# A change to a kernel

A Trainium2 kernel in raw Bass. Each change is traced through the code before it is run; then its result is given, and at the end why.

## The inputs

From the reference program:

~~~python
kernel_name = 'mk_seq_postln_d1_jaxref_r8_6734e9'
~~~

The reference program's inputs, by name, type and shape:

~~~text
L0_attn_x: float32 [8, 256, 128]
L0_attn_Wq: float32 [128, 128]
L0_attn_bq: float32 [128]
L0_attn_Wk: float32 [128, 8]
L0_attn_bk: float32 [8]
L0_attn_Wv: float32 [128, 8]
L0_attn_bv: float32 [8]
L0_attn_Wo: float32 [128, 128]
L0_attn_bo: float32 [128]
L0_ffn_g1: float32 [128]
L0_ffn_g2: float32 [128]
L0_ffn_wq: float32 [128, 1024]
L0_ffn_wk: float32 [128, 256]
L0_ffn_wv: float32 [128, 256]
L0_ffn_wo: float32 [1024, 128]
L0_ffn_router_w: float32 [128, 8]
L0_ffn_router_b: float32 [8]
L0_ffn_w1: float32 [8, 128, 256]
L0_ffn_w2: float32 [8, 128, 256]
L0_ffn_w3: float32 [8, 256, 128]
~~~

## The kernel

This version passes the check below. Parts that the changes do not touch are left out, as marked.

~~~python
from contextlib import ExitStack
import numpy as np
import concourse.bass as bass
from concourse import mybir
F32 = mybir.dt.float32
F32R = mybir.dt.float32r
BF16 = mybir.dt.bfloat16
ALU = mybir.AluOpType
ACT = mybir.ActivationFunctionType
AX = mybir.AxisListType
P = 128
NB, T, C = 8, 256, 128
NT = T // P
NTILES = NB * NT
H = 16
DA = C // H
DB = 64
HKV = 4
G = H // HKV
E, HID = 8, 256
CAP = NB * T // E
# ... lines 22 to 35 stand in the diff
BLOCKS = {DIAG0: (0, 0), OFF: (0, 1), DIAG1: (1, 1)}
CHUNKS = [(DIAG0, 0), (DIAG0, 1), (OFF, 0), (DIAG1, 0), (OFF, 1), (DIAG1, 1)]
KINDS_A = [DIAG0, OFF, DIAG1]
CHUNKS_A = [(kind, half) for kind in KINDS_A for half in range(2)]
NCH = len(CHUNKS)
ORDER = [("TA", "tv0"), ("TA", "tv1"), ("MA", "am0"), ("MA", "am1"), ("MB", "bm0"), ("MB", "bm1"),
# ... lines 42 to 48 left out
         ("PA", "qkv"), ("TB", "xfT"), ("SA", "av0"), ("PB", "r00"), ("PB", "r01"), ("PB", "r02"), ("TB", "lg"),
         ("PB", "r10"), ("PB", "r11"), ("PB", "r12"), ("SA", "av1"),
# ... lines 51 to 59 stand in the diff
    def __init__(self, banks):
        self.banks, self.at = banks, {}
        for step in range(FIRST, NB):
            for stage, name in ORDER:
# ... lines 64 to 79 stand in the diff
        return self.at[step, name] % self.banks
    def full(self, step, name):
# ... lines 82 to 84 left out
RING = Ring(4)
# ... lines 86 to 96 left out
    sb = np.concatenate([-np.sin(ang), np.sin(ang)], -1)
# ... lines 98 to 103 left out
    before = np.tile(np.tri(E, k=-1, dtype=np.float32).reshape(1, -1), (P, 1))
# ... lines 105 to 116 left out
CF_ID, CF_ROT, CF_IOTA, CF_DOWN, CF_ONES = 0, P, P + ROT, P + ROT + E, P + ROT + 2 * E
# ... lines 118 to 125 left out
E_A, E_B = len(CHUNKS_A), len(CHUNKS)
RG = P // 4
NROW = 3 * DA
# ... lines 129 to 132 left out
def build(nc, x, Wq, bq, Wk, bk, Wv, bv, Wo, bo, g1, g2, wq, wk, wv, wo, router_w, router_b,
          w1, w2, w3, cf, cb, out):
    with ExitStack() as ctx:
        inv_dram = nc.dram_tensor("inv_dram", (2 * H, P), F32, kind="Internal").ap()
        xs_dram = nc.dram_tensor("xs_dram", (ROWS + NB * T, C), F32, kind="Internal").ap()
        ys_dram = [nc.dram_tensor(f"ys_dram{i}", (P * n + 1, C), F32, kind="Internal").ap()
                   for i, n in enumerate(COUNT)]
        def rows(dram, lo, hi):
            return dram[P * lo:P * hi, :].rearrange("(t p) c -> p t c", p=P)
        def sb(name, shape, dt=F32):
            return ctx.enter_context(nc.sbuf_tensor(name, shape, dt))
        def psum(name, shape):
            return ctx.enter_context(nc.psum_tensor(name, shape, F32))
        def sem(name):
            return ctx.enter_context(nc.semaphore(name))
        ps_st = psum("ps_st", [P, 2, 2, 512])
        ps_r = psum("ps_r", [P, RING.banks, 512])
# ... lines 150 to 157 left out
        down = cft[:, CF_DOWN:CF_DOWN + E]
        spare = cft[:, CF_SPARE:CF_SPARE + NTILES]
        full_tiles = cft[:, CF_FULL:CF_FULL + 4]
        before = cft[:, CF_BEFORE:CF_BEFORE + E * E].rearrange("p (e f) -> p e f", e=E)
# ... lines 162 to 181 left out
        xf_all = x_all
# ... lines 183 to 210 left out
        vb = [sb(f"vb{u}", [P, NT, HKV, DB]) for u in range(2)]
        pvb = [sb(f"pvb{u}", [P, HKV // 2, NT, 512]) for u in range(2)]
        smb = sb("smb", [P, NT, 512])
# ... lines 214 to 226 left out
        ysb = flat_q[:, COUNT[0] * C:COUNT[0] * C + 4 * C].rearrange("p (a t c) -> p a t c", a=2, c=C)
# ... lines 228 to 234 left out
        oT = sb("oT", [P, HKV // 2, NT, G, P])
# ... lines 236 to 240 left out
        xf = sb("xf", [P, NT, C])
        xfT = sb("xfT", [P, T])
# ... lines 243 to 259 left out
        chosen = sb("chosen", [P, NTILES, E], BF16)
        over = late[:, 832:832 + 4 * E].rearrange("p (e j) -> p e j", e=E)
        pref = late[:, 864:864 + E * E].rearrange("p (e f) -> p e f", e=E)
        ended = late[:, 928:928 + COUNT[0] * E]
# ... lines 264 to 269 stand in the diff
        carrier = sb("carrier", [P, 1])
        map_in, share_in, keep_in = sem("map_in"), sem("share_in"), sem("keep_in")
        ch_in = sem("ch_in")
# ... lines 273 to 275 left out
        prod_e = sem("prod_e")
        hid_in = sem("hid_in")
# ... lines 278 to 284 stand in the diff
        wb_in = sem("wb_in")
        w12_in, w3_in = sem("w12_in"), sem("w3_in")
# ... lines 287 to 291 left out
        free = [sem(f"free{b}") for b in range(RING.banks)]
        sc_a, sc_b = sem("sc_a"), sem("sc_b")
        probs_a, probs_b = sem("probs_a"), sem("probs_b")
# ... lines 295 to 307 left out
        b_dma = sem("b_dma")
        inv_in = sem("inv_in")
        oT_in = sem("oT_in")
# ... lines 311 to 315 left out
        z_in = sem("z_in")
# ... lines 317 to 330 left out
        def emptied(eng, s, name):
            eng.wait_ge(free[RING.bank(s, name)], RING.freed(s, name) + 1)
# ... lines 333 to 337 left out
        def _(sp):
# ... lines 339 to 356 left out
            def divisors(s):
# ... lines 358 to 360 left out
                for b in range(2):
                    nc.sync.dma_start(oT[DB * b:DB * (b + 1)].rearrange("p k t g c -> p (k t g c)"),
                                      inv_dram[H * b:H * (b + 1), :].rearrange("(o h) c -> o (h c)", o=1)
                                      .broadcast_to([DB, H * P])) \
                        .then_inc(b_dma, 16)
            def row_of_max_a(s, t):
                emptied(sp, s, f"nm{t}")
                rows = qta[NROW::RG, :, P * t:P * (t + 1)]
                nc.sync.dma_start(rows.bitcast(F32), nega[t][:, :].bitcast(F32)).then_inc(r_dma[t], 16)
            for s in range(FIRST, NB):
                on = stages(s)
                if s + AHEAD["TA"] == NB:
                    sp.wait_ge(x1_in, NB)
# ... lines 374 to 391 left out
            sp.wait_ge(oT_in, 1 + NB - 1)
            nc.sync.dma_start(w3s, w3.rearrange("e (k p) c -> p e k c", p=P)).then_inc(w3_in, 16)
# ... lines 394 to 406 stand in the diff
                                  z_all[:, lo:hi, :]).then_inc(out_dma, 16)
            sp.wait_ge(out_dma, 16 * len(FINAL))
        @block.gpsimd
        def _(pool):
# ... lines 411 to 413 left out
            nc.gpsimd.memset(oT[:, 0, 0, 0, 0:1], 0.0).then_inc(oT_in, 1)
# ... lines 415 to 421 left out
            for u in range(2):
                ins = nc.gpsimd.memset(va[u][:, :, DA:DA + 1], 1.0)
            ins.then_inc(prep, 1)
            pool.wait_ge(c_in, C_IN)
            nc.gpsimd.tensor_copy(nrow[:, :, :].rearrange("p h (t c) -> p (h t) c", t=NT),
                                  kmask.unsqueeze(1).broadcast_to([P, H * NT, P])).then_inc(prep, 1)
# ... lines 428 to 440 left out
            def add_rotary(s, t):
                for i in range(3):
                    emptied(pool, s, f"p{t}{i}")
                    w = 512 if i < 2 else HKV * DB
                    part = qkr[:, t, 512 * i:512 * i + w]
                    nc.gpsimd.tensor_tensor(part, part, prod[:, (3 * t + i) % 2, 0:w], ALU.add).then_inc(add_in, 1)
            def scatter(i, lo, hi, src):
                pool.wait_ge(sc_in, i + 1)
                pool.wait_ge(z_dma, 48)
                for k in range(lo, hi):
                    nc.gpsimd.indirect_dma_start(xs_dram[:, :], bass.IndirectOffsetOnAxis(sidx[:, k:k + 1], 0),
                                                 src[:, k - lo, :], None).then_inc(sc_dma, 16)
            def keep_inputs(lo, hi, src):
                for k in range(lo, hi):
                    ins = nc.gpsimd.tensor_tensor(src[:, k - lo, :], src[:, k - lo, :],
                                                  wx[:, k:k + 1].broadcast_to([P, C]), ALU.mult)
                ins.then_inc(keep_in, 1)
            def gather(k, i, f):
                nc.gpsimd.indirect_dma_start(yg[i][:, k - PASSES[i][0], :], None, ys_dram[i][:, :],
# ... lines 460 to 466 stand in the diff
                            oT[:, k], pvb[1 - u][:, k, :, :].rearrange("p t (g c) -> p t g c", g=G), oT[:, k], ALU.mult)
                    ins.then_inc(oT_in, 1)
# ... lines 469 to 477 left out
                if "PB" in on:
                    pool.wait_ge(add_in, 6 * (s + 2) + 6)
                    if "SB" in on:
                        pool.wait_ge(full, RING.full(s, "sm1"))
# ... lines 482 to 486 left out
                if "TB" in on:
                    pool.wait_ge(xf_in, m + 1)
                    nc.gpsimd.tensor_copy(xf_all[:, NT * m:NT * (m + 1), :], xf[:, :, :]).then_inc(xfa_in, 1)
            lo, hi = PASSES[0]
            pool.wait_ge(sc_dma, 16 * (hi - lo))
            pool.wait_ge(share_in, 1)
# ... lines 493 to 515 stand in the diff
        def _(pe):
            order = iter(RING.at)
            def fill(s, name):
                assert next(order) == (s, name)
                b, f = RING.bank(s, name), RING.freed(s, name)
                if f > 0:
                    pe.wait_ge(free[b], f)
# ... lines 523 to 545 left out
            def scores_a(s, c):
                n = s + AHEAD["SA"]
                kind = KINDS_A[c]
                kt, qt = BLOCKS[kind]
# ... lines 550 to 557 left out
                for a in range(4):
                    rows = slice(RG * a, RG * a + NROW + 1)
# ... lines 560 to 632 left out
            def project_out(s):
                for t in range(NT):
                    o = fill(s, f"bo{t}")
                    if t == 0:
                        pe.wait_ge(oT_in, 1 + s)
# ... lines 638 to 655 left out
            def counts(part):
                lo, hi = PARTS[part]
                pe.wait_ge(oh_in, part + 1)
                fill(NB - (part == 0), f"cnt{part}")
                o = counted(part)
                nc.tensor.matmul(o, tri, oh_b[:, :, lo:hi, :], start=True, stop=False, skip_group_check=True)
                for i in range(hi - 1):
                    first = max(lo, i + 1)
                    mm = nc.tensor.matmul(o[:, :, first - lo:, :], cbt[:, CB_ONES:CB_ONES + P],
                                          oh_b[:, :, i, :].unsqueeze(2).broadcast_to([P, 2, hi - first, E]),
                                          start=False, stop=i == hi - 2, skip_group_check=True)
# ... lines 667 to 673 stand in the diff
                                 skip_group_check=True)
                for k in range(lo, hi):
                    mm = nc.tensor.matmul(o[:, k - lo + 1:, :], cbt[:, CB_ONES:CB_ONES + P],
                                          chosen[:, k, :].unsqueeze(1).broadcast_to([P, hi - k, E]),
# ... lines 678 to 683 stand in the diff
                    for j, kind in enumerate(blocks):
                        for b in range(2):
# ... lines 686 to 690 left out
            def scores(s, pair):
# ... lines 692 to 696 left out
                for c, o in zip(chunks, banks):
                    kind, half = CHUNKS[c]
                    kt, qt = BLOCKS[kind]
                    if c < 2:
                        pe.wait_ge(probs_a, E_A * min(s + AHEAD["SA"] - 1, NB - 1) + (E_A - 1 + c))
                    if s or c > 1:
                        pe.wait_ge(probs_b, E_B * s + (c - 1))
# ... lines 704 to 707 left out
                for c, o in zip(chunks, banks):
                    kind, half = CHUNKS[c]
                    kt, qt = BLOCKS[kind]
                    kk, qq = slice(P * kt, P * (kt + 1)), slice(P * qt, P * (qt + 1))
                    for kl, ql in ((False, False), (True, False), (False, True)):
                        for b in range(2):
                            rows = slice(DB * b, DB * (b + 1))
# ... lines 715 to 735 left out
            def values(s, i):
                if "SB" not in stages(s):
                    return
                qt, pair = i // 2, i % 2
                o = fill(s, f"bv{i}")
                pe.wait_ge(probs_b, s * E_B + (1, 2, 4, NCH)[i])
                blocks = [(DIAG0, 0)] if qt == 0 else [(OFF, 0), (DIAG1, 1)]
                for j, (kind, kt) in enumerate(blocks):
                    for b in range(2):
                        hk = 2 * pair + b
                        mm = nc.tensor.matmul(o[DB * b:DB * (b + 1), :], vb[s % 2][:, kt, hk, :],
                                              pt_b(kind)[:, G * hk:G * (hk + 1), :], start=j == 0,
                                              stop=j == len(blocks) - 1, tile_position=(0, DB * b))
                mm.then_inc(full, 1)
            def weights(s, qt):
                if "SB" not in stages(s):
                    return
                if s == NB - 1:
                    wide_weights(s, qt)
                    return
                o = fill(s, f"sm{qt}")
                blocks = [DIAG0] if qt == 0 else [OFF, DIAG1]
                for j, kind in enumerate(blocks):
                    for hk in range(HKV):
                        mm = nc.tensor.matmul(o[RG * hk:RG * (hk + 1), :], ones_f[:, 0:RG],
                                              pt_b(kind)[:, G * hk:G * (hk + 1), :], start=j == 0,
                                              stop=j == len(blocks) - 1, tile_position=(0, RG * hk))
                mm.then_inc(full, 1)
# ... lines 764 to 778 left out
            def step(s):
# ... lines 780 to 801 left out
                if s == NB - 1:
                    counts(0)
                maxima_a(s, 2, 4)
                if "TA" in on:
                    project_out_a(s)
# ... lines 807 to 818 stand in the diff
                if "PB" in on:
                    pe.wait_ge(xn_in, s + AHEAD["PB"] + 1)
                    turn_x(s, "bx", xn)
                if "TB" in on:
                    project_out(s)
                maxima_a(s, 8, 10)
# ... lines 825 to 832 stand in the diff
                if "PB" in on:
                    project(s, 1)
# ... lines 835 to 863 left out
            def turn_slots(n, i, g):
                for k, (lo, hi) in enumerate(CHUNKS_X[i]):
                    if lo <= g[0] < hi:
                        pe.wait_ge(xe_in[i][k], 16)
                o = fill(NB, f"xg{n}")
                for t, tile in enumerate(g):
# ... lines 870 to 878 stand in the diff
                    expert.update(zip(tiles, at))
            def up(n, i, g):
                emptied(pe, NB, f"xg{n}")
                if n > 1:
                    pe.wait_ge(prod_e, n - 1)
                for t, tile in enumerate(g):
                    mm = nc.tensor.matmul(ps_st[:, n % 2, t, :], xgT[n % 2][:, P * t:P * (t + 1)],
                                          w12_flat[:, bass.ds(expert[tile] * 2, 2 * HID)], start=True, stop=True)
                mm.then_inc(up_full, 1)
            def turn_hidden(n, g):
                pe.wait_ge(hid_in, n + 1)
                o = fill(NB, f"ht{n}").rearrange("p (t k c) -> p t k c", t=2, k=HK)
                for t in range(len(g)):
                    for k in range(HK):
                        mm = nc.tensor.transpose(o[:, t, k, :], hid[:, n % 2, t, P * k:P * (k + 1)], ident)
                mm.then_inc(full, 1)
            def down(n, g):
                emptied(pe, NB, f"ht{n}")
                o = fill(NB, f"dn{n}")
                for t, tile in enumerate(g):
                    at = expert.pop(tile)
                    for k in range(HK):
# ... lines 901 to 910 stand in the diff
                        project_out(NB)
                    if name == "xfT":
                        turn_tokens(NB)
                    if name == "lg":
                        logits(NB)
# ... lines 916 to 942 stand in the diff
                nc.vector.tensor_tensor(root.a[:, :], root.r0[:, :], root.r0[:, :], ALU.mult).then_inc(chain, 1)
# ... lines 944 to 946 left out
                nc.vector.tensor_scalar(root.a[:, :], root.a[:, :], -0.5, 1.5, ALU.mult, ALU.add).then_inc(chain, 1)
# ... lines 948 to 950 left out
            def mean_square(src, root, chain, at, var):
                for t in range(NT):
                    nc.vector.tensor_tensor_reduce(junk[:, t, :], src[:, t, :], src[:, t, :], 1.0, 0.0, ALU.mult,
                                                   ALU.add, root.ss[:, t:t + 1]).then_inc(chain, 1)
# ... lines 955 to 958 left out
            def reduce_rows(s, name, lo, hi, heads_of):
                for i in range(lo, hi):
                    b = filled(dve, s, f"{name}{i}")
                    nc.vector.tensor_reduce(heads_of(i), ps_r[:, b, :].rearrange("p (h k) -> p h k", h=4 if i < 4 else 2),
                                            AX.X, ALU.max).then_inc(free[b], 1)
# ... lines 964 to 975 left out
            def rotate_a(s):
# ... lines 977 to 986 left out
                half = DA // 2
# ... lines 988 to 1025 left out
            def layernorm_a(s):
# ... lines 1027 to 1029 left out
                for t in range(NT):
                    ins = nc.vector.tensor_scalar(x1_all[:, NT * m + t, :], y_a[:, t, :], mv[:, t, 0:1],
# ... lines 1032 to 1034 left out
            def rotate(s, t):
                n = s + AHEAD["PB"]
                for i in range(3):
# ... lines 1038 to 1044 left out
                    half = DB // 2
# ... lines 1046 to 1057 left out
            def split(s, t):
                u, n = s % 2, s + AHEAD["PB"]
                for i in range(3):
# ... lines 1061 to 1064 left out
                    if i < 2:
                        ins = nc.vector.tensor_tensor(qlo[u][:, 4 * i:4 * i + 4, cols], src,
                                                      qhi[u][:, 4 * i:4 * i + 4, cols].bitcast(F32), ALU.subtract)
                    else:
                        for k in range(2):
                            half = slice(DB * k, DB * (k + 1))
                            ins = nc.vector.tensor_tensor(klo[u][half, :, cols], src[half, 0:2],
                                                          kdiag[u][half, :, k, cols].bitcast(F32), ALU.subtract)
                    ins.then_inc(free[b], 1)
            def invert(s):
                dve.wait_ge(s_dma, 32 * s)
                nc.vector.reciprocal(sums[:, :], sums[:, :]).then_inc(inv_sb, 1)
            def step(s):
# ... lines 1078 to 1087 left out
                if s == NB - 1:
                    first_choices(0)
                    admit(0)
# ... lines 1091 to 1097 stand in the diff
                maxima(s, 2, 4)
                if "TA" in on:
# ... lines 1100 to 1105 left out
                if "PB" in on:
                    dve.wait_ge(r0_p, n + 1)
                    newton(root_p, chain_p, CHAIN_B * n + 2)
                    for t in range(NT):
                        ins = nc.vector.scalar_tensor_tensor(xn[:, t, :], x1[:, t, :], root_p.r[:, t:t + 1],
                                                             g1b[:, :], ALU.mult, ALU.mult)
                    ins.then_inc(xn_in, 1)
# ... lines 1113 to 1121 left out
                if "TB" in on:
# ... lines 1123 to 1126 left out
                    for t in range(NT):
                        ins = nc.vector.scalar_tensor_tensor(xf[:, t, :], y[:, t, :], root_t.r[:, t:t + 1],
                                                             g2b[:, :], ALU.mult, ALU.mult)
                    ins.then_inc(xf_in, 1)
# ... lines 1131 to 1135 left out
                    rotate_a(s)
                if "PB" in on:
                    split(s, 0)
                if s == NB - 1:
                    divide_values(s, 0)
                if "TB" in on:
                    take_logits(s, m)
                if "PB" in on:
                    split(s, 1)
            at = [0]
            def link(ins):
                at[0] += 1
# ... lines 1148 to 1168 stand in the diff
                    link(ins)
                else:
                    ins.then_inc(oT_in, 1)
            def residual(s, m):
                for t in range(NT):
                    b = filled(dve, s, f"bo{t}")
                    TT(y[:, t, :], ps_r[:, b, 0:C], x1_all[:, NT * m + t, :], ALU.add).then_inc(free[b], 1)
                for t in range(NT):
                    emptied(dve, s, f"bo{t}")
                TT(z_all[:, NT * m:NT * (m + 1), :], x1_all[:, NT * m:NT * (m + 1), :], y[:, :, :], ALU.add) \
                    .then_inc(z_in, 1)
            def take_logits(s, m):
                b = filled(dve, s, "lg")
                V.tensor_copy(lg_all[:, NT * m:NT * (m + 1), :],
                              ps_r[:, b, 0:NT * E].rearrange("p (t e) -> p t e", t=NT)).then_inc(free[b], 1)
            def first_choices(part):
# ... lines 1185 to 1191 stand in the diff
                    link(TT(rt[:, 0, here], src, top[:, k, here].unsqueeze(2).broadcast_to([P, n, E]), ALU.is_equal))
                    link(TT(rt[:, 0, here], rt[:, 0, here], down.unsqueeze(1).broadcast_to([P, n, E]), ALU.mult))
                    link(V.tensor_reduce(ru[:, 0, here], rt[:, 0, here], AX.X, ALU.max))
                    link(TT(oh[:, k, here], rt[:, 0, here], ru[:, 0, here].unsqueeze(2).broadcast_to([P, n, E]),
# ... lines 1196 to 1201 left out
                TT(ru[:, 1, here], top[:, 1, here], top[:, 0, here], ALU.subtract).then_inc(oh_in, 1)
            def admit(part):
                lo, hi = PARTS[part]
                n = hi - lo
                here = slice(lo, hi)
                s = NB - (part == 0)
                b = filled(dve, s, f"cnt{part}")
                V.tensor_copy(rt[:, :, here], counted(part)).then_inc(free[b], 1)
                emptied(dve, s, f"cnt{part}")
                link(TT(rv[:, here], rt[:, 0, here], rt[:, 1, here], ALU.add))
                for k, seen in enumerate((rt[:, 0, here], rv[:, here])):
                    link(V.scalar_tensor_tensor(oh[:, k, here], seen, float(CAP), oh[:, k, here], ALU.is_lt, ALU.mult))
                for k in range(2):
                    link(TT(rt[:, k, here], oh[:, k, here], iota.unsqueeze(1).broadcast_to([P, n, E]), ALU.mult))
                link(TT(rv[:, here], rt[:, 0, here], rt[:, 1, here], ALU.max))
                link(V.tensor_reduce(slot[:, 0, here], rv[:, here], AX.X, ALU.max))
                TT(chosen[:, here], iota.unsqueeze(1).broadcast_to([P, n, E]),
                   slot[:, 0, here].unsqueeze(2).broadcast_to([P, n, E]), ALU.is_equal).then_inc(ch_in, 1)
            def shares(lo, hi, count):
                here = slice(lo, hi)
                dve.wait_ge(e_in, count)
# ... lines 1223 to 1227 left out
                link(TT(score[:, :, here], score[:, :, here], fits[:, :, here], ALU.subtract))
                link(TT(wy[:, here], fits[:, 0, here], fits[:, 1, here], ALU.add))
                TT(wx[:, here], score[:, 0, here], score[:, 1, here], ALU.add).then_inc(share_in, 1)
            def slots(i):
# ... lines 1232 to 1238 stand in the diff
                        full_tiles.unsqueeze(1).broadcast_to([P, E, 4]), ALU.is_gt))
                link(V.tensor_reduce(held, over[:, :, :], AX.X, ALU.add))
                link(TT(pref[:, :, :], held.unsqueeze(1).broadcast_to([P, E, E]), before, ALU.mult))
                link(V.tensor_reduce(first, pref[:, :, :], AX.X, ALU.add))
                link(V.tensor_scalar(last, first, float(P), float(P * START[i]), ALU.mult, ALU.add))
                TT(rt[:, 0, here], ranked(i)[:, 0:n, :], last.unsqueeze(1).broadcast_to([P, n, E]), ALU.add) \
                    .then_inc(free[b], 1)
# ... lines 1246 to 1256 left out
                V.tensor_scalar(tmap[:, START[i]:START[i] + count], ahead[:, 0:count], float(E - 1), float(HID),
                                ALU.min, ALU.mult).then_inc(map_in, 1)
# ... lines 1259 to 1263 left out
                step(s)
            def newton_root(v, a, r):
# ... lines 1266 to 1276 stand in the diff
                    dve.wait_ge(hid_in, n - 1)
                t = len(g)
                TT(gated[:, n % 2, 0:t, :], asb[:, n % 2, 0:t, :], ps_st[:, n % 2, 0:t, HID:], ALU.mult) \
                    .then_inc(prod_e, 1)
            def take_hidden(n, g):
                b = filled(dve, NB, f"ht{n}")
                w = len(g) * HID
                V.tensor_copy(hidT[:, n % 2].rearrange("p t k c -> p (t k c)")[:, 0:w], ps_r[:, b, 0:w]) \
                    .then_inc(free[b], 1)
            def take_outputs(n, g):
                b = filled(dve, NB, f"dn{n}")
                if n > 1:
# ... lines 1289 to 1310 stand in the diff
                for i in range(lo, hi):
                    ins = V.bn_aggr(fmv[:, i, :], fstat[:, i, :])
                link(ins)
                fv, fa, fr = (froot[:, x, lo:hi] for x in range(3))
                link(V.tensor_scalar(fv, fmv[:, lo:hi, 1], EPS_LN, None, ALU.add))
                newton_root(fv, fa, fr)
                for i in range(lo, hi):
# ... lines 1318 to 1330 stand in the diff
                    for t in range(NT):
# ... lines 1332 to 1365 stand in the diff
            nc.scalar.preload_act_table_set("natural_log_exp_and_others")
            act.wait_ge(w_in, W_IN)
# ... lines 1368 to 1374 left out
            def exp_a(s, c):
                n = s + AHEAD["SA"]
                kind, half = CHUNKS_A[c]
# ... lines 1378 to 1381 left out
            def exp(s, c):
                if "SB" in stages(s):
                    kind, half = CHUNKS[c]
                    act.wait_ge(sc_b, s * E_B + c + 1)
                    nc.scalar.activation(pt_b(kind)[:, 8 * half:8 * half + 8, :],
                                         ps_st[:, c % 2, :, :].rearrange("p b (h t) -> p (b h) t", h=4),
                                         ACT.Exp, scale=DB ** -0.5).then_inc(probs_b, 1)
            def neg_max(s):
# ... lines 1390 to 1392 left out
                nc.scalar.activation(negmax[:, :], ps_r[0:NT * H, b, 0:P], ACT.Copy, scale=-1.0) \
                    .then_inc(free[b], 1)
            def turned_x(s, name, xT):
                b = filled(act, s, name)
                nc.scalar.activation(xT[:, :], ps_r[:, b, 0:T], ACT.Copy).then_inc(free[b], 1)
# ... lines 1398 to 1433 left out
            def high_parts(s, t):
                u = s % 2
                for i in range(3):
# ... lines 1437 to 1439 left out
                    if i < 2:
                        ins = nc.scalar.activation(qhi[u][:, 4 * i:4 * i + 4, cols], src, ACT.Copy)
# ... lines 1442 to 1446 left out
            def turned_tokens(s):
                b = filled(act, s, "xfT")
                nc.scalar.activation(xfT[:, :], ps_r[:, b, 0:T], ACT.Copy).then_inc(free[b], 1)
# ... lines 1450 to 1506 left out
            def weigh(lo, hi, count):
                act.wait_ge(oh_in, count)
                nc.scalar.activation(ru[:, 2, lo:hi], ru[:, 1, lo:hi], ACT.Exp).then_inc(e_in, 1)
            for s in range(FIRST, NB):
                step(s)
            def copy(n, g):
                act.wait_ge(up_full, n + 1)
                if n > 1:
                    act.wait_ge(prod_e, n - 1)
                t = len(g)
                nc.scalar.activation(asb[:, n % 2, 0:t, :], ps_st[:, n % 2, 0:t, 0:HID], ACT.Copy).then_inc(a_in, 1)
            def take_slots(n, g):
                b = filled(act, NB, f"xg{n}")
                w = len(g) * P
                nc.scalar.activation(xgT[n % 2][:, 0:w], ps_r[:, b, 0:w], ACT.Copy).then_inc(free[b], 1)
            def gelu(n, g):
                act.wait_ge(prod_e, n + 1)
                if n > 1:
                    filled(act, NB, f"ht{n - 2}")
# ... lines 1526 to 1546 stand in the diff
def kernel(**inputs):
    import concourse.bacc as bacc
# ... lines 1549 to 1560 left out
~~~

## The check

Each version is built for the chip and then run in the instruction-level simulator with its race detector on. The run must end, and the outputs must be finite and agree with the reference within bounds. A version can fail by a data race, a semaphore race, a deadlock, NaN or inf, wrong values, a read of memory that it has not written, or a refusal by the build. The simulator fills memory that was never written with NaN and refuses most reads of bytes that still belong to an earlier tile.

## Change 1, to the kernel above

~~~diff
--- before.py
+++ after.py
@@ -22,14 +22,17 @@
 EPS_LN, EPS_RMS = 1e-5, 1e-6
 NEG = -1e30
 PASSES = [(0, NTILES - 2 * NT), (NTILES - 2 * NT, NTILES)]
-PARTS = [PASSES[0], (NTILES - 2 * NT, NTILES - NT), (NTILES - NT, NTILES)]
+PARTS = PASSES
 COUNT = [hi - lo + E - 1 for lo, hi in PASSES]
 START = [0, COUNT[0]]
 ROWS = P * 4 * E
 assert P * sum(COUNT) < ROWS
-GROUPS = [[list(range(START[i] + k, START[i] + min(k + 2, COUNT[i]))) for k in range(0, COUNT[i], 2)] for i in range(2)]
+GROUPS = [(i, list(range(START[i] + k, START[i] + min(k + 2, COUNT[i])))) for i in range(2) for k in range(0, COUNT[i], 2)]
+NG = len(GROUPS)
+NG0 = (COUNT[0] + 1) // 2
 CHUNKS_X = [[(START[i] + k, START[i] + min(k + 4, COUNT[i])) for k in range(0, COUNT[i], 4)] for i in range(2)]
-FINAL = [(0, 6), (6, 12), (12, 16)]
+GATHERS = [(0, 6), (6, 12), (12, 16)]
+FINAL = PASSES
 QA = DA * (H + 1)
 QB = (H + HKV) * DB
 DIAG0, OFF, DIAG1 = 0, 1, 2
@@ -51,9 +54,8 @@
          ("PA", "qT0"), ("PA", "qT1"), ("PA", "kT0"), ("PA", "kT1")]
 AHEAD = {"PA": 4, "MA": 3, "SA": 3, "TA": 2, "PB": 2, "MB": 1, "SB": 0, "TB": -1}
 FIRST = -AHEAD["PA"]
-AT_LAST = {"bv0": ["bv0", "cnt0"], "bv2": ["bv2", "rk0"], "sm0": ["ws00", "ws01"], "sm1": ["ws10", "ws11"]}
-BETWEEN = {(0, 0, 0): ["cnt1"], (0, 0, 1): ["bo0", "bo1"], (0, 2, 1): ["xfT"], (0, 3, 0): ["lg"], (0, 4, 0): ["cnt2"],
-           (0, 5, 0): ["rk1"]}
+AT_LAST = {"bv0": ["bv0", "cnt0"], "sm0": ["ws00", "ws01", "rk0"], "bv3": [], "sm1": ["ws10", "ws11", "bv3"]}
+BETWEEN = {(0, 1): ["bo0", "bo1"], (2, 1): ["xfT"], (3, 0): ["lg"], (4, 0): ["cnt1"], (5, 0): ["rk1"]}
 def stages(step):
     return {x for x, a in AHEAD.items() if 0 <= step + a < NB}
 class Ring:
@@ -64,16 +66,12 @@
                 if stage in stages(step):
                     for n in AT_LAST.get(name, [name]) if step == NB - 1 else [name]:
                         self.add(step, n)
-        n = 0
-        for i, groups in enumerate(GROUPS):
-            self.add(NB, f"xg{n}")
-            for k in range(len(groups)):
-                for name in BETWEEN.get((i, k, 0), []) + [f"ht{n - 1}"] * (k > 0) \
-                        + [f"xg{n + 1}"] * (k + 1 < len(groups)) + [f"dn{n - 2}"] * (k > 1) + BETWEEN.get((i, k, 1), []):
-                    self.add(NB, name)
-                n += 1
-            for name in (f"ht{n - 1}", f"dn{n - 2}", f"dn{n - 1}"):
+        self.add(NB, "xg0")
+        for n in range(NG + 1):
+            for name in BETWEEN.get((n, 0), []) + [f"ht{n - 1}"] * (n > 0) + [f"xg{n + 1}"] * (n + 1 < NG) \
+                    + [f"dn{n - 2}"] * (n > 1) + BETWEEN.get((n, 1), []):
                 self.add(NB, name)
+        self.add(NB, f"dn{NG - 1}")
     def add(self, step, name):
         self.at[step, name] = len(self.at)
     def bank(self, step, name):
@@ -264,6 +262,7 @@
         held, first, last = (late[:, 1096 + E * i:1096 + E * (i + 1)] for i in range(3))
         ahead = late[:, 1120:1120 + COUNT[0]]
         fits, score = (late[:, at:at + 2 * NTILES].rearrange("p (k t) -> p k t", k=2) for at in (736, 1220))
+        inv_t = sb("inv_t", [P, 512 // RG])
         wy, wx = (late[:, at:at + NTILES] for at in (768, 784))
         fmv = late[:, 1140:1140 + 2 * NTILES].rearrange("p (t k) -> p t k", k=2)
         froot = late[:, 1172:1172 + 3 * NTILES].rearrange("p (k t) -> p k t", k=3)
@@ -278,7 +277,7 @@
         zx_in, z_dma, sc_in, sc_dma = sem("zx_in"), sem("z_dma"), sem("sc_in"), sem("sc_dma")
         xe_in = [[sem(f"xe_in{i}{k}") for k in range(len(CHUNKS_X[i]))] for i in range(2)]
         ys_dma = [sem("ys_dma0"), sem("ys_dma1")]
-        yg_in = [sem(f"yg_in{i}") for i in range(len(FINAL))]
+        yg_in = [sem(f"yg_in{i}") for i in range(len(GATHERS))]
         chain_f, fin_in = sem("chain_f"), sem("fin_in")
         inv_sb = sem("inv_sb")
         w_in, c_in = sem("w_in"), sem("c_in")
@@ -394,13 +393,10 @@
             sp.wait_ge(sc_dma, 16 * (PASSES[0][1] - PASSES[0][0]))
             for k, (lo, hi) in enumerate(CHUNKS_X[0]):
                 nc.sync.dma_start(xe[0][:, lo:hi, :], rows(xs_dram, lo, hi)).then_inc(xe_in[0][k], 16)
-            n = 0
-            for i, groups in enumerate(GROUPS):
-                for g in groups:
-                    emptied(sp, NB, f"dn{n}")
-                    nc.sync.dma_start(rows(ys_dram[i], g[0] - START[i], g[-1] + 1 - START[i]), ysb[:, n % 2, 0:len(g), :]) \
-                        .then_inc(ys_dma[n % 2], 16)
-                    n += 1
+            for n, (i, g) in enumerate(GROUPS):
+                emptied(sp, NB, f"dn{n}")
+                nc.sync.dma_start(rows(ys_dram[i], g[0] - START[i], g[-1] + 1 - START[i]), ysb[:, n % 2, 0:len(g), :]) \
+                    .then_inc(ys_dma[n % 2], 16)
             for i, (lo, hi) in enumerate(FINAL):
                 sp.wait_ge(fin_in, i + 1)
                 nc.sync.dma_start(out.rearrange("b (t p) c -> p (b t) c", p=P)[:, lo:hi, :],
@@ -460,7 +456,7 @@
                                              bass.IndirectOffsetOnAxis(gidx[:, k:k + 1], 0)).then_inc(yg_in[f], 16)
             for s in range(FIRST, NB):
                 on, u, m = stages(s), s % 2, s - 1
-                if "TB" in on and s < NB - 1:
+                if "TB" in on:
                     pool.wait_ge(b_dma, 32 * s)
                     for k in range(HKV // 2):
                         ins = nc.gpsimd.tensor_tensor(
@@ -493,23 +489,21 @@
             keep_inputs(lo, hi, xf_all)
             pool.wait_ge(xfa_in, NB - 1)
             pool.wait_ge(xf_in, NB)
-            scatter(1, *PARTS[1], xf_all[:, PARTS[1][0]:, :])
-            scatter(1, *PARTS[2], xf)
+            scatter(1, NTILES - 2 * NT, NTILES - NT, xf_all[:, NTILES - 2 * NT:, :])
+            scatter(1, NTILES - NT, NTILES, xf)
             pool.wait_ge(sc_dma, 16 * NTILES)
             for k, (lo, hi) in enumerate(CHUNKS_X[1]):
                 nc.gpsimd.dma_start(xe[1][:, lo - START[1]:hi - START[1], :], rows(xs_dram, lo, hi)) \
                     .then_inc(xe_in[1][k], 16)
             pool.wait_ge(share_in, 2)
-            keep_inputs(*PARTS[1], xf_all[:, PARTS[1][0]:, :])
-            keep_inputs(*PARTS[2], xf)
-            n = len(GROUPS[0])
+            keep_inputs(NTILES - 2 * NT, NTILES - NT, xf_all[:, NTILES - 2 * NT:, :])
+            keep_inputs(NTILES - NT, NTILES, xf)
             for a in range(2):
-                pool.wait_ge(ys_dma[a], 16 * ((n + 1 - a) // 2))
+                pool.wait_ge(ys_dma[a], 16 * ((NG0 + 1 - a) // 2))
             for k in range(*PASSES[0]):
                 gather(k, 0, k // 6)
-            n += len(GROUPS[1])
             for a in range(2):
-                pool.wait_ge(ys_dma[a], 16 * ((n + 1 - a) // 2))
+                pool.wait_ge(ys_dma[a], 16 * ((NG + 1 - a) // 2))
             for k in range(*PASSES[1]):
                 gather(k, 1, 2)
         @block.tensor
@@ -667,7 +661,7 @@
                 mm.then_inc(full, 1)
             def ranks(i):
                 lo, hi = PASSES[i]
-                pe.wait_ge(ch_in, (1, 3)[i])
+                pe.wait_ge(ch_in, i + 1)
                 fill(NB - 1 + i, f"rk{i}")
                 o = ranked(i)
                 nc.tensor.matmul(o[:, 0:hi - lo, :], tri, chosen[:, lo:hi, :], start=True, stop=False,
@@ -678,6 +672,7 @@
                                           start=False, stop=k == hi - 1, skip_group_check=True)
                 mm.then_inc(full, 1)
             def wide_weights(s, qt):
+                pe.wait_ge(probs_b, s * E_B + (2, NCH)[qt])
                 for k in range(HKV // 2):
                     o = fill(s, f"ws{qt}{k}")
                     blocks = [DIAG0] if qt == 0 else [OFF, DIAG1]
@@ -807,12 +802,12 @@
                 maxima(s, 2, 4)
                 values(s, 1)
                 weights(s, 0)
+                if s == NB - 1:
+                    ranks(0)
                 scores(s, 1)
                 maxima_a(s, 4, 6)
                 maxima(s, 4, 6)
                 values(s, 2)
-                if s == NB - 1:
-                    ranks(0)
                 maxima_a(s, 6, 8)
                 max_rows_a(s, 0)
                 scores(s, 2)
@@ -825,8 +820,12 @@
                 maxima(s, 6, 8)
                 if "PB" in on:
                     project(s, 0)
-                values(s, 3)
-                weights(s, 1)
+                if s == NB - 1:
+                    weights(s, 1)
+                    values(s, 3)
+                else:
+                    values(s, 3)
+                    weights(s, 1)
                 maxima_a(s, 10, 12)
                 max_rows_a(s, 1)
                 maxima(s, 8, 10)
@@ -870,9 +869,10 @@
                     mm = nc.tensor.transpose(o[:, P * t:P * (t + 1)], xe[i][:, tile - START[i], :], ident)
                 mm.then_inc(full, 1)
             expert = {}
-            def find_experts(i, k):
-                tiles = [tile for g in GROUPS[i][k:k + 2] for tile in g]
+            def find_experts(n):
+                tiles = [tile for _, g in GROUPS[n:n + 2] for tile in g]
                 if tiles:
+                    pe.wait_ge(map_in, GROUPS[min(n + 1, NG - 1)][0] + 1)
                     _, at = nc.values_load_multi_w_load_instructions(
                         tmap[0:1, tiles[0]:tiles[-1] + 1], engines=[mybir.EngineType.PE],
                         min_val=0, max_val=(E - 1) * HID)
@@ -901,10 +901,10 @@
                         mm = nc.tensor.matmul(o[:, C * t:C * (t + 1)], hidT[:, n % 2, t, k, :],
                                               w3_flat[:, bass.ds(at + C * k, C)], start=k == 0, stop=k == HK - 1)
                 mm.then_inc(full, 1)
-            def between(i, k, half):
-                for name in BETWEEN.get((i, k, half), []):
-                    if name in ("cnt1", "cnt2"):
-                        counts(int(name[3:]))
+            def between(n, half):
+                for name in BETWEEN.get((n, half), []):
+                    if name == "cnt1":
+                        counts(1)
                     if name == "rk1":
                         ranks(1)
                     if name == "bo0":
@@ -916,27 +916,23 @@
             pe.wait_ge(w12_in, 32)
             pe.wait_ge(w3_in, 16)
             pe.wait_ge(probs_b, NB * E_B)
-            n = 0
-            for i, groups in enumerate(GROUPS):
-                pe.wait_ge(map_in, i + 1)
-                turn_slots(n, i, groups[0])
-                find_experts(i, 0)
-                for k, g in enumerate(groups):
-                    up(n, i, g)
-                    if k % 2:
-                        find_experts(i, k + 1)
-                    between(i, k, 0)
-                    if k > 0:
-                        turn_hidden(n - 1, groups[k - 1])
-                    if k + 1 < len(groups):
-                        turn_slots(n + 1, i, groups[k + 1])
-                    if k > 1:
-                        down(n - 2, groups[k - 2])
-                    between(i, k, 1)
-                    n += 1
-                turn_hidden(n - 1, groups[-1])
-                down(n - 2, groups[-2])
-                down(n - 1, groups[-1])
+            turn_slots(0, *GROUPS[0])
+            find_experts(0)
+            for n, (i, g) in enumerate(GROUPS):
+                up(n, i, g)
+                if n % 2:
+                    find_experts(n + 1)
+                between(n, 0)
+                if n > 0:
+                    turn_hidden(n - 1, GROUPS[n - 1][1])
+                if n + 1 < NG:
+                    turn_slots(n + 1, *GROUPS[n + 1])
+                if n > 1:
+                    down(n - 2, GROUPS[n - 2][1])
+                between(n, 1)
+            turn_hidden(NG - 1, GROUPS[NG - 1][1])
+            down(NG - 2, GROUPS[NG - 2][1])
+            down(NG - 1, GROUPS[NG - 1][1])
         @block.vector
         def _(dve):
             def newton(root, chain, at):
@@ -1091,7 +1087,6 @@
                     invert_weights(s, 0)
                     slots(0)
                     shares(*PASSES[0], 1)
-                    scale_values(s, 1 - s % 2)
                 maxima_a(s, 2, 4)
                 if "TA" in on:
                     residual_a(s)
@@ -1148,21 +1143,20 @@
                 ins.then_inc(chain_r, 1)
                 dve.wait_ge(chain_r, at[0])
             TT, V = nc.vector.tensor_tensor, nc.vector
-            def scale_values(s, u):
-                dve.wait_ge(b_dma, 32 * s)
-                for k in range(HKV // 2):
-                    ins = TT(oT[:, k], pvb[u][:, k, :, :].rearrange("p t (g c) -> p t g c", g=G), oT[:, k], ALU.mult)
-                ins.then_inc(oT_in, 1)
             def invert_weights(s, t):
+                turned = vb[0][:, :, :, :].rearrange("p t k d -> p (t k d)")
                 for k in range(HKV // 2):
                     b = filled(dve, s, f"ws{t}{k}")
-                    V.reciprocal(smb[:, k, :], ps_r[:, b, :]).then_inc(free[b], 1)
+                    V.transpose(turned, ps_r[:, b, :]).then_inc(free[b], 1)
+                    emptied(dve, s, f"ws{t}{k}")
+                    link(V.reciprocal(inv_t[:, :], turned.rearrange("p (j r) -> p j r", r=RG)[:, :, 0]))
+                    link(V.transpose(smb[:, k, :].rearrange("p (j r) -> p j r", r=RG),
+                                     inv_t[:, :].unsqueeze(2).broadcast_to([P, 512 // RG, RG])))
             def divide_values(s, t):
                 if t == 0:
                     filled(dve, s, "bo1")
                 emptied(dve, s, ("bv1", "bv3")[t])
                 for k in range(HKV // 2):
-                    emptied(dve, s, f"ws{t}{k}")
                     ins = TT(oT[:, k, t], pvb[s % 2][:, k, t, :].rearrange("p (g c) -> p g c", g=G),
                              smb[:, k, :].rearrange("p (g c) -> p g c", g=G), ALU.mult)
                 if t == 0:
@@ -1185,7 +1179,7 @@
                 lo, hi = PARTS[part]
                 n = hi - lo
                 here = slice(lo, hi)
-                emptied(dve, NB - 2 + part, "lg")
+                emptied(dve, NB - 2 + 2 * part, "lg")
                 src = lg_all[:, here, :]
                 for k in range(2):
                     link(V.tensor_reduce(top[:, k, here], src, AX.X, ALU.max))
@@ -1232,7 +1226,7 @@
                 lo, hi = PASSES[i]
                 n, count = hi - lo, COUNT[i]
                 here = slice(lo, hi)
-                dve.wait_ge(ch_in, (1, 3)[i])
+                dve.wait_ge(ch_in, i + 1)
                 b = filled(dve, NB - 1 + i, f"rk{i}")
                 total = ranked(i)[:, n, :]
                 link(TT(over[:, :, :], total.unsqueeze(2).broadcast_to([P, E, 4]),
@@ -1266,11 +1260,11 @@
                 I32 = mybir.dt.int32
                 link(V.tensor_scalar(a.bitcast(I32), v.bitcast(I32), 1, None, ALU.logical_shift_right))
                 link(V.tensor_scalar(r.bitcast(I32), a.bitcast(I32), -1, 0x5f3759df, ALU.mult, ALU.add))
+                link(V.tensor_scalar(v, v, -0.5, None, ALU.mult))
                 for _ in range(3):
                     link(TT(a, r, r, ALU.mult))
                     link(TT(a, a, v, ALU.mult))
-                    link(V.tensor_scalar(a, a, -0.5, 1.5, ALU.mult, ALU.add))
-                    link(TT(r, r, a, ALU.mult))
+                    link(V.scalar_tensor_tensor(r, a, 1.5, r, ALU.add, ALU.mult))
             def gate(n, g):
                 dve.wait_ge(a_in, n + 1)
                 if n > 1:
@@ -1289,22 +1283,22 @@
                     dve.wait_ge(ys_dma[n % 2], 16 * (n // 2))
                 V.tensor_copy(ysb[:, n % 2, 0:len(g), :], ps_r[:, b, 0:len(g) * C].rearrange("p (t c) -> p t c", c=C)) \
                     .then_inc(free[b], 1)
-            def combine(f):
-                lo, hi = FINAL[f]
-                i = f // 2
-                dve.wait_ge(keep_in, (1, 3)[i])
-                dve.wait_ge(yg_in[f], 16 * (hi - lo))
+            def add_kept(lo, hi, count):
+                dve.wait_ge(keep_in, count)
                 for k in range(lo, hi):
-                    kept = xf[:, k - PARTS[2][0], :] if k >= PARTS[2][0] else xf_all[:, k, :]
+                    kept = xf[:, k - (NTILES - NT), :] if k >= NTILES - NT else xf_all[:, k, :]
                     ins = TT(z_all[:, k, :], z_all[:, k, :], kept, ALU.add)
                 link(ins)
+            def add_outputs(part):
+                lo, hi = GATHERS[part]
+                i = part // 2
+                dve.wait_ge(yg_in[part], 16 * (hi - lo))
                 for k in range(lo, hi):
                     ins = V.scalar_tensor_tensor(z_all[:, k, :], yg[i][:, k - PASSES[i][0], :], wy[:, k:k + 1],
                                                  z_all[:, k, :], ALU.mult, ALU.add)
                 link(ins)
             def layernorm(f):
                 lo, hi = FINAL[f]
-                combine(f)
                 for i in range(lo, hi):
                     ins = V.bn_stats(fstat[:, i, :], z_all[:, i, :])
                 link(ins)
@@ -1318,13 +1312,11 @@
                     ins = V.tensor_scalar(z_all[:, i, :], z_all[:, i, :], fmv[:, i, 0:1], froot[:, 2, i:i + 1],
                                           ALU.subtract, ALU.mult)
                 ins.then_inc(fin_in, 1)
-            def between(i, k, half):
-                if (i, k, half) == (0, 0, 0):
-                    admit(1)
-                if (i, k, half) == (0, 0, 1):
+            def between(n, half):
+                if (n, half) == (0, 1):
                     residual(NB, NB - 1)
                     mean_square(y, root_t, chain_t, CHAIN_B * (NB - 1), var_t)
-                if (i, k, half) == (0, 1, 0):
+                if (n, half) == (1, 0):
                     dve.wait_ge(var_t, NB)
                     newton_root(root_t.v[:, :], root_t.a[:, :], root_t.r[:, :])
                     dve.wait_ge(xfa_in, NB - 1)
@@ -1332,34 +1324,41 @@
                         ins = V.scalar_tensor_tensor(xf[:, t, :], y[:, t, :], root_t.r[:, t:t + 1], g2b[:, :],
                                                      ALU.mult, ALU.mult)
                     ins.then_inc(xf_in, 1)
-                if (i, k, half) == (0, 3, 0):
+                if (n, half) == (3, 0):
                     take_logits(NB, NB - 1)
-                    first_choices(2)
-                if (i, k, half) == (0, 4, 0):
-                    admit(2)
-                if (i, k, half) == (0, 5, 0):
+                    first_choices(1)
+                if (n, half) == (4, 0):
+                    admit(1)
+                if (n, half) == (5, 0):
                     slots(1)
-                if (i, k, half) == (0, 8, 1):
+                if (n, half) == (8, 1):
                     shares(*PASSES[1], 2)
+                if (n, half) == (12, 1):
+                    dve.wait_ge(z_in, NB)
+                    add_kept(0, 6, 1)
+                if (n, half) == (13, 1):
+                    add_kept(6, 12, 1)
+                if (n, half) == (14, 1):
+                    add_kept(12, 16, 3)
+                if (n, half) == (15, 1):
+                    add_outputs(0)
             invert_weights(NB - 1, 1)
             divide_values(NB - 1, 1)
-            first_choices(1)
-            n = 0
-            for i, groups in enumerate(GROUPS):
-                for k, g in enumerate(groups):
-                    gate(n, g)
-                    between(i, k, 0)
-                    if k > 0:
-                        take_hidden(n - 1, groups[k - 1])
-                    if k > 1:
-                        take_outputs(n - 2, groups[k - 2])
-                    between(i, k, 1)
-                    n += 1
-                take_hidden(n - 1, groups[-1])
-                take_outputs(n - 2, groups[-2])
-                take_outputs(n - 1, groups[-1])
-            for f in range(len(FINAL)):
-                layernorm(f)
+            for n, (i, g) in enumerate(GROUPS):
+                gate(n, g)
+                between(n, 0)
+                if n > 0:
+                    take_hidden(n - 1, GROUPS[n - 1][1])
+                if n > 1:
+                    take_outputs(n - 2, GROUPS[n - 2][1])
+                between(n, 1)
+            take_hidden(NG - 1, GROUPS[NG - 1][1])
+            take_outputs(NG - 2, GROUPS[NG - 2][1])
+            take_outputs(NG - 1, GROUPS[NG - 1][1])
+            add_outputs(1)
+            layernorm(0)
+            add_outputs(2)
+            layernorm(1)
         @block.scalar
         def _(act):
             nc.scalar.dma_start(x_all[:, 0:NT, :], x[0].rearrange("(t p) c -> p t c", p=P)).then_inc(x0_in, 16)
@@ -1526,21 +1525,18 @@
                 t = len(g)
                 nc.scalar.activation(hid[:, n % 2, 0:t, :], gated[:, n % 2, 0:t, :], ACT.Gelu).then_inc(hid_in, 1)
             nc.scalar.preload_act_table_set("gelu_and_others")
-            n = 0
-            for i, groups in enumerate(GROUPS):
-                take_slots(n, groups[0])
-                for k, g in enumerate(groups):
-                    copy(n, g)
-                    if k + 1 < len(groups):
-                        take_slots(n + 1, groups[k + 1])
-                    gelu(n, g)
-                    if (i, k) == (0, 2):
-                        turned_tokens(NB)
-                    if (i, k) == (0, 7):
-                        nc.scalar.preload_act_table_set("natural_log_exp_and_others")
-                        weigh(*PASSES[1], 3)
-                        nc.scalar.preload_act_table_set("gelu_and_others")
-                    n += 1
+            take_slots(0, GROUPS[0][1])
+            for n, (i, g) in enumerate(GROUPS):
+                copy(n, g)
+                if n + 1 < NG:
+                    take_slots(n + 1, GROUPS[n + 1][1])
+                gelu(n, g)
+                if n == 2:
+                    turned_tokens(NB)
+                if n == 7:
+                    nc.scalar.preload_act_table_set("natural_log_exp_and_others")
+                    weigh(*PASSES[1], 2)
+                    nc.scalar.preload_act_table_set("gelu_and_others")
 _NAMES = ["L0_attn_x", "L0_attn_Wq", "L0_attn_bq", "L0_attn_Wk", "L0_attn_bk", "L0_attn_Wv", "L0_attn_bv",
           "L0_attn_Wo", "L0_attn_bo", "L0_ffn_g1", "L0_ffn_g2", "L0_ffn_wq", "L0_ffn_wk", "L0_ffn_wv",
           "L0_ffn_wo", "L0_ffn_router_w", "L0_ffn_router_b", "L0_ffn_w1", "L0_ffn_w2", "L0_ffn_w3"]
~~~

### Trace

1. Hunks in order.
- PARTS becomes PASSES; GROUPS is flattened with NG and NG0; FINAL becomes PASSES; GATHERS is added.
- AT_LAST and BETWEEN change: `rk0` follows `ws01`, and `bv3` moves behind `ws10`, `ws11`. Ring slots at step NB are rebuilt as one continuous list.
- `inv_t` is added, [P, 16] fp32. `yg_in` is sized by GATHERS.
- SP's store loop is flattened (ysb, ys_dma).
- Pool scales oT at s = 7 too; scatter, keep and gather bounds become literals.
- PE: ch_in targets change, wide_weights gains a probs_b wait, ranks(0) moves, weights(7,1) precedes values(7,3), find_experts waits on map_in, and the group loop is continuous.
- DVE: scale_values is removed, invert_weights uses two 32×32 transposes through vb[0] and inv_t, newton_root is refactored, combine is split, and the group loop is continuous.
- ACT: the group loop is continuous and weigh's oh_in target becomes 2.

2. Constants: NTILES = 16 and PASSES = [(0,12),(12,16)]. COUNT = [19,11] and START = [0,19]. GROUPS has 10 + 6 = 16 entries, so NG = 16 and NG0 = 10. PARTS now has two parts, so oh_in and ch_in finish at 2. The targets `i + 1`, `part + 1` and weigh's 2 agree. first_choices(1) waits on `NB - 2 + 2 * part` = 8, the last `lg`, which covers tiles 12..15.

3. Ring at step NB: xg0, xg1, bo0, bo1, ht0, xg2, ht1, xg3, dn0, xfT, lg, ht2, xg4, dn1, cnt1, ht3, xg5, dn2, rk1, and so on. PE's loop for n = 0 gives up(0), turn_slots(1), bo. For n = 3 it gives lg, ht2, xg4, dn1. The end gives ht15, dn14, dn15, matching range(NG + 1) plus the final add. Taken alone, each fill waits for the slot four earlier: cnt1 needs lg (DVE at (3,0)), rk1 needs cnt1 (DVE at (4,0)), ht1 needs bo0 (DVE at (0,1)). No cycle appears inside this section.

4. AT_LAST at step 7 needs the same test. The stages on there satisfy `0 <= step + a < NB`: SB (7+0) and TB (7-1). MB gives 8 and the rest more, so only SB and TB names receive slots. ORDER ends with line 49, holding `("TB", "xfT")` and `("TB", "lg")`, line 50 and line 51. No `bv` or `sm` name is on lines 41, 49, 50 or 51, so they sit on lines 42 to 48, before xfT and lg. PE runs project_out(7), which fills bo0 and bo1, before the weights(1)/values(3) pair, and fill asserts the order, so the bo slots come earlier.

5. The tail before step NB was therefore bv3, ws10, ws11, xfT, lg, and is now ws10, ws11, bv3, xfT, lg. Call ws10's index a: ws11 = a+1, bv3 = a+2, xfT = a+3, lg = a+4. With `RING = Ring(4)`, lg has ws10's bank.

6. Can an unseen slot lie between this group and lg and alter the distance? In the passing order, lg is four behind bv3. One more slot would have put it four behind ws10, whose release comes only after DVE's step loop; more slots would have made an earlier fill need ws10. Since DVE's step 7 needs lg, that version would have blocked. Hence there is no extra slot, and the new distance from ws10 to lg is exactly four.

7. Who releases ws10? PE's `fill` does `if f > 0: pe.wait_ge(free[b], f)`, where f counts releases of earlier tenants; `emptied` waits for `freed + 1`. Thus fill(7,"lg") waits for ws10's release. The printed increment is in invert_weights: `V.transpose(turned, ps_r[:, b, :]).then_inc(free[b], 1)`. For t = 1 it is called by `invert_weights(NB - 1, 1)`, placed after the DVE loop whose body is `step(s)`. Inside step only `invert_weights(s, 0)` appears.

8. Can DVE reach that call? DVE's step(7) runs `if "TB" in on: take_logits(s, m)`, and TB is on at s = 7. take_logits begins `b = filled(dve, s, "lg")`, waiting for PE's logits(7). PE is at fill(7,"lg"), waiting on free[b] for ws10. DVE waits on lg, and its ws10 release comes later in its own stream. Each engine's wait blocks its instruction stream, so neither proceeds. ACT cannot substitute: no ACT line reads ws10, and SP and Pool do not release it. In the old order lg needed only bv3, while ws10 and ws11 were next needed by xg0 and cnt1, after DVE had taken lg.

9. Remaining places: the transpose algebra. Wide sums repeat within a 32-row block. turned[32q+r, 32j+i] = ps[32q+i, 32j+r]; column i = 0 gives inv_t[32q+r, j] = 1/S[q, 32j+r]. The second transpose of the broadcast yields smb[32q+i, 32j+r] = 1/S[q, 32j+r]. The Trainium skill's Vector page says DVE transposes by 32×32 blocks, which is what this uses. turned has 2·4·64 = 512 columns. Step 7 values use vb[1]; PE's vb[0] reads at step 6 precede ws00, since matmuls complete in program order. Links order inv_t and smb.

10. oT_in: the memset gives 1 and Pool gives 7 for s = 1..7, so project_out(7) gets its 8. divide_values(7,1) would give 9 for project_out(8). divide_values(7,0) follows bo1, so Pool's oT update precedes it. The removed scale_values loses no increment.

11. Flattened groups: find_experts(8) reads tiles 16..18 under map_in 1, and find_experts(10) waits for 2. hidT reuse: turn_hidden(n) follows down(n-2) in PE order, so take_hidden(n) is ordered. ysb reuse at n = 10 waits for 80 on ys_dma[0], after n = 8. Gather waits are 80/80 for pass 0 and 128/128 for both passes.

12. newton_root: v becomes -0.5v after the seed is read; a = r²·v and r = (a + 1.5)·r, the same iteration. The add_kept and add_outputs pieces are linked, with keep_in 1 then 3 matching one keep_inputs call for pass 0 and two for pass 1.

13. Weighing: the cycle at step 7 is certain on every schedule and is met before the expert section. PE should stop at fill(7,"lg") awaiting ws10, with DVE stopped in take_logits(7,6) awaiting lg. Other changed parts show no earlier fault. The forecast is a deadlock.

Verdict before the run: it deadlocks (chance of passing: 4 in 100).

### Result

The version deadlocked.

~~~text
DeadlockException: Deadlock detected!
simulate(): machine quiescent with 16 timeline(s) still parked — deadlock:
  Core 0: PE waits for ACT, ACT waits for PE.
  Core 0: PE is stuck at I-3461 (EventSemaphore, just before kernel.py:646)
~~~

## Trying a fix

Step 8 found this: PE at `fill(7,"lg")` awaits `ws10`. Line 646, six lines above its place in the first listing, likely lies in `logits`, and I-3461 is its ring wait. ACT also increments `free`, which likely explains ACT's name. DVE must release `ws10` before `take_logits`.

~~~diff
--- before.py
+++ after.py
@@ -1134,4 +1134,5 @@
                 if s == NB - 1:
                     divide_values(s, 0)
+                    invert_weights(s, 1)
                 if "TB" in on:
                     take_logits(s, m)
@@ -1343,5 +1344,4 @@
                 if (n, half) == (15, 1):
                     add_outputs(0)
-            invert_weights(NB - 1, 1)
             divide_values(NB - 1, 1)
             for n, (i, g) in enumerate(GROUPS):
~~~

DVE now releases ws10 and ws11 before it waits for lg, and PE fills both before lg, so the cycle opens with the new slot order kept. `divide_values(s, 0)` ends in `link`, so its reads of smb finish before the overwrite; release counts stay equal. xg0 then needs ws11, already free. The risk is a hidden fault in the flattened expert section or the split final sums, which have not yet run. Chance of passing: 82 in 100.

The patched version passed the check.

The run confirms that the version ends with agreeing values; it was not run on a chip. The patch cures the cycle and keeps the new slot order. It gives up taking `lg` before the second inversion. "xg0 then needs ws11, already free" names the right slot, but PE may still wait there. The readings of line 646 and of ACT's name guess at left-out lines.

## Why change 1 failed

With `RING = Ring(4)`, a fill waits for the release of the tenant four slots back, and that release may not stand behind its consumer's wait for the new tenant. The first half comes from the printed `fill`; the body of `filled` is left out, and its wait for the new tenant is read from its uses. Before the change the order bv3, ws10, ws11, xfT, lg protected the late `invert_weights(NB - 1, 1)`, since lg needed only bv3. A chip run would hang too (not run): the debugging page of the Trainium skill lists an unsatisfiable set of semaphore waits as a cause of hangs.

The trace in hindsight. The trace's forecast was right, and steps 5 to 8 decided it. Step 8's claim about ACT rested partly on left-out lines, and step 6 inferred the missing ORDER lines from the passing version. Step 1 is wrong that the gather bounds become literals: they stay `PASSES[0]` and `PASSES[1]`, and only the waits before them now use `NG0` and `NG`. This does not touch the forecast. The patched version agrees with both, since moving one DVE call suffices. The message names ACT where the trace named DVE, and the printed lines make that label only likely explained. The patched version reached the changes in the transposes, oT_in counts, flattened groups and newton_root, and showed no fault there in the simulator.

To carry over. When a change reorders tenants of a shared bank ring, recompute which earlier tenant each fill waits for, and check that its release does not depend, directly or through another engine, on the new tenant or on anything the filling engine does after that fill.
